# A change to a kernel

A Trainium2 kernel in raw Bass. Each change is traced through the code before it is run; then its result is given, and at the end why.

## The inputs

From the reference program:

~~~python
kernel_name = 'mk_metaformer_d1_conv_nchw1024_r4_504821'
~~~

The reference program's inputs, by name, type and shape:

~~~text
x: float32 [8, 256, 16, 16]
L0_conv_w1: float32 [8, 8]
L0_conv_b1: float32 [8]
L0_conv_gn_gamma: float32 [8]
L0_conv_gn_beta: float32 [8]
L0_conv_w_dw: float32 [8, 1, 3, 3]
L0_conv_b_dw: float32 [8]
L0_conv_w_pw: float32 [8, 8]
L0_conv_b_pw: float32 [8]
L0_conv_w_fp: float32 [8, 8]
L0_conv_b_fp: float32 [8]
L0_ffn_Wg: float32 [256, 8]
L0_ffn_W1: float32 [8, 256, 1024]
L0_ffn_b1: float32 [8, 1024]
L0_ffn_W2: float32 [8, 1024, 256]
L0_ffn_b2: float32 [8, 256]
~~~

## The kernel

This version passes the check below. Parts that the changes do not touch are left out, as marked.

~~~python
from contextlib import ExitStack
import numpy as np
import concourse.bass as bass
from concourse import mybir
ALU = mybir.AluOpType
ACT = mybir.ActivationFunctionType
AX_X = mybir.AxisListType.X
F32 = mybir.dt.float32
F16 = mybir.dt.float16
I32 = mybir.dt.int32
U32 = mybir.dt.uint32
U8 = mybir.dt.uint8
P = 128
B, C, H, W = 8, 256, 16, 16
PX = H * W
NTOK = B * PX
NBLK = NTOK // P
CG = 8
# ... lines 19 to 24 left out
TAPS = 3
E, F, TOP_K = 8, 1024, 2
DC, FC = C // P, F // P
SLOTS_MOST = NTOK * TOP_K
TILES = SLOTS_MOST // P + E - 1
TCOL = TILES + 1
TROWS = NTOK + P
EPS_C, EPS_G = 1e-6, 1e-5
XS, WS, HS, GS = 64.0, 256.0, 16.0, 16384.0
LOW = -3e38
# ... lines 35 to 51 stand in the diff
TINY = 1e-30
def _columns(widths):
    at, out = 0, {}
    for name, n in widths:
        out[name] = slice(at, at + n)
        at += n
    return out, at
CONST, NCONST = _columns([("ident", P), ("blocks", P), ("resize", H), ("own", CG),
                          ("tiles", TCOL), ("before", E * E), ("steps", NBLK), ("token", NBLK), ("rev", E),
                          ("spare", 1), ("minusrow", 1), ("spread", P), ("dft", DC * NMIX)])
C16, NC16 = _columns([("ident", P), ("earlier", P), ("ones", P), ("bias", P), ("iota", P), ("tiles", TCOL)])
PAR, NPAR = _columns([("w1", CG), ("wpw", CG), ("wdw", 9), ("b1", 1), ("gamma", 1), ("beta", 1),
                      ("bdw", 1), ("bpw", 1), ("bfp", 1), ("betarow", CG), ("wfp", CG * CG),
                      ("bpwrow", P), ("wg", HALVES * E), ("b1e", E * FC)])
def build(nc, x_tok, const, const16, params, w1, w2, b2, out):
    with ExitStack() as ctx:
        def sb(name, shape, dt=F32):
            return ctx.enter_context(nc.sbuf_tensor(name, shape, dt))
        def sem(name):
            return ctx.enter_context(nc.semaphore(name))
# ... lines 72 to 74 left out
        late = wt[:, EARLY * EXPERT:].bitcast(F32)
# ... lines 76 to 88 left out
        xt = sb("xt", [P, NBLK, C])
        fb = sb("fb", [P, 6144])
        cst = sb("cst", [P, NCONST])
        c16 = sb("c16", [P, NC16], F16)
        par = sb("par", [P, NPAR])
        b2t = sb("b2t", [P, NBIAS, C])
        b1t = sb("b1t", [P, NBIAS, FC])
        perm = sb("perm", [P, E], U32)
        def view(at, n, dt=F32):
            v = fb[:, at:at + n]
            return v if dt is F32 else v.bitcast(dt)
        tapw = view(1024, TAPS * 96).rearrange("p (k m) -> p k m", m=96)
        coefw = view(1312, 4 * P).rearrange("p (t m) -> p t m", m=P)
        shifted = [view(at, 512) for at in (1824, 2336, 0, 512)]
        rf = view(2848, 2 * 512).rearrange("p (s n) -> p s n", s=2)
        xc = rf
        sq = view(3872, 2 * 2 * NF).rearrange("p (s n) -> p s n", s=2)
# ... lines 106 to 119 stand in the diff
        hhi = view(3584, F, F16).rearrange("p (s n) -> p s n", s=2)
        hlo = view(4608, F, F16).rearrange("p (s n) -> p s n", s=2)
        yb = view(5632, 2 * C).rearrange("p (s n) -> p s n", s=2)
        bn6 = sb("bn6", [P, NBLK, 6])
# ... lines 124 to 129 left out
        eps_c, eps_g = eps[:, 0:1], eps[:, 1:2]
# ... lines 131 to 153 left out
        tmv = sb("tmv", [P, NBLK, 2])
        trs = sb("trs", [P, NBLK])
        trs64 = sb("trs64", [P, NBLK])
        lg = sb("lg", [P, NBLK, E])
        best = sb("best", [P, 2, NBLK])
        sgl = sb("sgl", [P, NBLK, E])
        sel16 = sb("sel16", [P, NBLK, E], F16)
# ... lines 161 to 172 stand in the diff
        gates = sb("gates", [P, TCOL])
        found = sb("found", [P, TCOL])
        ps = ctx.enter_context(nc.psum_tensor("ps", [P, 8, 512], F32))
        QB, WB = [6, 7], [0, 1]
        xT_ps = ps[:, 0, 0:256].bitcast(F16)
# ... lines 178 to 183 left out
        stg_in = [sem(f"stg_in{i}") for i in range(NSTG)]
        bias_in = [sem(f"bias_in{i}") for i in range(NBIAS)]
        perm_done = sem("perm_done")
        spare_set = sem("spare_set")
        t_out = sem("t_out")
# ... lines 189 to 191 left out
        lo_done = sem("lo_done")
        dve_step = sem("dve_step")
# ... lines 194 to 200 left out
        var_t = sem("var_t")
        dev_t = sem("dev_t")
# ... lines 203 to 224 left out
        map_done = sem("map_done")
        sig_done = sem("sig_done")
        z_done = sem("z_done")
        zt_done = sem("zt_done")
# ... lines 229 to 235 stand in the diff
        logit_done = sem("logit_done")
        sigl_done = sem("sigl_done")
        sel_done = sem("sel_done")
        prefix_mm = sem("prefix_mm")
        pay_done = sem("pay_done")
        hot_done = sem("hot_done")
        table_mm = sem("table_mm")
        table_done = sem("table_done")
        spare_zero = sem("spare_zero")
        g_in = [sem(f"g_in{i}") for i in range(UNROLL)]
        add_out = sem("add_out")
        xT_mm = sem("xT_mm")
        xT_done = sem("xT_done")
# ... lines 249 to 255 left out
        def quarter(h, part):
            at, q = h // QUARTERS * EXPERT, h % QUARTERS
            if q < DC:
                return wt[:, at + part * PIECE + q * F:at + part * PIECE + (q + 1) * F]
# ... lines 260 to 267 stand in the diff
            piece = stg[:, h % NSTG, :]
            return piece if h % QUARTERS < DC else piece.rearrange("p (f d) -> p f d", d=C)
        w1_dram = w1.rearrange("e (c p) f -> e p c f", p=P)
        w2_dram = w2.rearrange("e (c p) d -> e p c d", p=P)
        out_rows = out[0:NTOK, :].rearrange("(k p) c -> p k c", p=P)
# ... lines 273 to 275 left out
        cc = lambda name: cst[:, CONST[name]]
# ... lines 277 to 279 left out
        def _(sp):
            sp.dma_start(x_t := xt[:, 0:4, :], x_dram[:, 0:4, :]).then_inc(x_in[0], 16)
            sp.dma_start(par[:, :], params).then_inc(const_in, 16)
            sp.dma_start(cst[:, :], const).then_inc(const_in, 16)
            sp.dma_start(c16[:, :], const16).then_inc(const_in, 16)
            for q in range(1, 4):
                sp.dma_start(xt[:, 4 * q:4 * q + 4, :], x_dram[:, 4 * q:4 * q + 4, :]).then_inc(x_in[q], 16)
            sp.wait_ge(spare_zero, 1)
            sp.dma_start(xn_rows[NTOK:TROWS, :], zrow).then_inc(spare_set, 16)
# ... lines 289 to 337 stand in the diff
                for h in quarters_at(n):
                    if h + NSTG < NQ:
                        load(h + NSTG)
            sp.wait_ge(add_out, 16 * TILES)
        @block.gpsimd
        def _(pool):
            nc.gpsimd.memset(late[:, NBLK * C:NBLK * C + NT * PAD * PAD], 0.0).then_inc(pad_zero, 1)
# ... lines 345 to 349 left out
            def rows_lo(b):
                for k in (2 * b, 2 * b + 1):
                    pool.wait_ge(xhi_done, k + 1)
                    g.tensor_tensor(out=xrow[:, k, C:2 * C], in0=xn[:, k, :], in1=xrow[:, k, 0:C],
                                    op=ALU.subtract).then_inc(xlo_done, 1)
            for b in range(POOL_PADS):
# ... lines 356 to 363 stand in the diff
                    pool.wait_ge(padded, POOL_PADS)
                    pool.wait_ge(tr_copied, B)
                g.tensor_tensor(
                    out=gated[:, t].rearrange("p (h w) -> p h w", w=W), in0=xln_pad[:, t, 1:1 + H, 1:1 + W],
                    in1=sg[:, t, 0:H].unsqueeze(2).broadcast_to([P, H, W]), op=ALU.mult).then_inc(gate_row, 1)
# ... lines 369 to 373 left out
            for u in range(NT // 2):
# ... lines 375 to 378 left out
                for s in range(2):
                    t = 2 * u + s
                    g.tensor_tensor(
                        out=rf[:, u % 2, s * PX:(s + 1) * PX].rearrange("p (i j) -> p i j", j=W),
                        in0=cc("resize").unsqueeze(2).broadcast_to([P, H, W]),
                        in1=fm[:, t, :].unsqueeze(1).broadcast_to([P, H, W]), op=ALU.mult).then_inc(rf_done, 1)
            for b in range(B):
# ... lines 386 to 392 stand in the diff
                if i >= UNROLL:
                    pool.wait_ge(xT_mm, i - (UNROLL - 1))
                nc.gpsimd.indirect_dma_start(
                    out=xg[:, g, :], out_offset=None, in_=xn_rows,
# ... lines 397 to 409 stand in the diff
                    add(i - LEAD)
                if i + LEAD < TILES:
                    gather(i + LEAD)
        @block.scalar
        def _(act):
            def split_hi(h):
                act.wait_ge(stg_in[h % NSTG], 16 * (h // NSTG + 1))
                nc.scalar.activation(quarter(h, 0), staged(h), ACT.Copy, scale=WS).then_inc(hi_done, 1)
            def deviation(dst, var, eps, done):
                nc.scalar.activation(dst, var, ACT.Sqrt, bias=eps[:, 0:1]).then_inc(done, 1)
# ... lines 420 to 442 left out
            def shift(u):
# ... lines 444 to 446 left out
                for r in range(TAPS):
                    q = slice(32 * r, 32 * r + 32)
                    src, dst, n = max(r - 1, 0), max(1 - r, 0), H - abs(r - 1)
# ... lines 450 to 464 left out
            shift(2)
            act.wait_ge(mag_done, NT)
            nc.scalar.activation(mag, mag, ACT.Sqrt).then_inc(root_done, 1)
# ... lines 468 to 473 stand in the diff
                    if t == 0:
                        act.wait_ge(coef_done, 5)
                    if t >= 2:
                        act.wait_ge(z_done, t - 1)
# ... lines 478 to 513 stand in the diff
                if n >= 2:
                    act.wait_ge(h_done, n - 1)
                for f in range(FC):
                    a = nc.scalar.activation(hid[:, s, f * P:(f + 1) * P], h_ps(s)[:, f * P:(f + 1) * P],
                                             ACT.Gelu_apprx_tanh, bias=b1t[:, n % NBIAS, f:f + 1],
# ... lines 519 to 521 left out
        def _(pe):
# ... lines 523 to 530 left out
            def x_logits(b):
# ... lines 532 to 534 left out
                for k in range(2):
                    o = (2 * b + k) * E
                    for a in range(HALVES):
                        m = pe.matmul(ps[:, 7, o:o + E], xc[:, b % 2, a * PX + k * P:a * PX + (k + 1) * P],
                                      wgc[:, a, :], start=(b == 0 and k == 0 and a == 0), stop=(a == HALVES - 1),
                                      skip_group_check=True)
# ... lines 541 to 602 left out
            def back(b):
                if b == 0:
                    pe.wait_ge(gate_sig, 2)
                if b >= 2:
                    pe.wait_ge(t_done, b - 1)
# ... lines 608 to 632 left out
            pe.matmul(pre[:, 0:NBLK, :], before16, sel16[:, :, :], start=True, stop=False, skip_group_check=True)
            for k in range(NBLK):
                n = NBLK - k
                m = pe.matmul(pre[:, k + 1:NBLK + 1, :], ones16,
# ... lines 637 to 655 stand in the diff
            expert = [pe.alloc_register(f"expert{n}") for n in range(UNROLL)]
            def load_expert(n):
                pe.reg_load(expert[n % UNROLL], texp[0:1, n:n + 1])
            def piece(e, at, n):
                return wbytes[:, bass.ds(e * (2 * EXPERT) + 2 * at, 2 * n)].bitcast(F16)
# ... lines 661 to 681 stand in the diff
                        hi = piece(e1, c * F + f * P, P)
                        lo = piece(e1, PIECE + c * F + f * P, P)
                        pe.matmul(dst, hi, xT[:, s, c * P:(c + 1) * P], start=(c == 0 and f % 4 == 0), stop=False,
                                  skip_group_check=True)
                        pe.matmul(dst, hi, xT[:, s, (2 + c) * P:(3 + c) * P], start=False, stop=False,
                                  skip_group_check=True)
                        m = pe.matmul(dst, lo, xT[:, s, c * P:(c + 1) * P], start=False, stop=(c == DC - 1),
                                      skip_group_check=True)
                        if (f, c) == (FC - 1, DC - 1):
                            m.then_inc(l1_mm, 1)
                    if two:
                        w = piece(e2, 2 * PIECE + f * 2 * C, 2 * C)
                        hi = piece(e2, 2 * PIECE + f * 2 * C, C)
                        pe.matmul(y_ps(s), hhi[:, s, f * P:(f + 1) * P], w, start=(f == 0), stop=False)
                        m = pe.matmul(y_ps(s)[:, 0:C], hlo[:, s, f * P:(f + 1) * P], hi, start=False,
# ... lines 697 to 710 stand in the diff
            v = nc.vector
            steps = [0]
            def link(ins):
                steps[0] += 1
                ins.then_inc(dve_step, 1)
                dve.wait_ge(dve_step, steps[0])
            def split_lo(h):
                dve.wait_ge(hi_done, h + 1)
                v.scalar_tensor_tensor(out=quarter(h, 1), in0=staged(h), scalar=WS, in1=quarter(h, 0),
                                       op0=ALU.mult, op1=ALU.subtract).then_inc(lo_done, 1)
# ... lines 721 to 725 left out
            v.memset(eps_g, EPS_G).then_inc(eps_set, 1)
            v.memset(ones_row[:, :], 1.0)
            v.memset(w1d[:, :], 1.0 / C).then_inc(small_ready, 1)
            def stats_c(b):
                if b % 2 == 0:
                    dve.wait_ge(x_in[b // 2], 16)
                for k in (2 * b, 2 * b + 1):
                    ins = v.bn_stats(bn6[:, k, :], xt[:, k, :])
                link(ins)
                for k in (2 * b, 2 * b + 1):
                    ins = v.bn_aggr(mv[:, k, :], bn6[:, k, :])
                ins.then_inc(var_c, 1)
            def norm_c(b):
                dve.wait_ge(dev_c, b + 1)
                link(v.reciprocal(rstd[:, 2 * b:2 * b + 2], dev[:, 2 * b:2 * b + 2]))
                for k in (2 * b, 2 * b + 1):
                    ins = v.tensor_scalar(xln_tok[:, k, :], xt[:, k, :], mv[:, k, 0:1], rstd[:, k:k + 1],
                                          ALU.subtract, ALU.mult)
                ins.then_inc(ln_done, 1)
            def power(t):
# ... lines 746 to 748 left out
                v.scalar_tensor_tensor(out=mag[:, t, :], in0=sq[:, t % 2, 0:NF], scalar=TINY, in1=sq[:, t % 2, NF:2 * NF],
                                       op0=ALU.max, op1=ALU.add).then_inc(mag_done, 1)
# ... lines 751 to 756 left out
            key, key_top = tot[:, 0:E], tot[:, E:2 * E]
            s1row, e1, m1 = prow[:, 0:CG], prow[:, 2 * CG:3 * CG], pcol[:, 0:1]
            link(v.tensor_reduce(out=m1, in_=par[:, PAR["betarow"]], axis=AX_X, op=ALU.max))
            v.tensor_scalar(prow[:, CG:2 * CG], par[:, PAR["betarow"]], m1, None, ALU.subtract).then_inc(exp_in, 1)
# ... lines 761 to 773 left out
            v.memset(tapw, 0.0).then_inc(dve_step, 1)
            steps[0] += 1
            dve.wait_ge(dve_step, steps[0])
            group = cc("blocks")[:, 0:P:CG]
            for k in range(TAPS * TAPS):
                ins = v.tensor_scalar(tapw[:, k % TAPS, k // TAPS * 32:k // TAPS * 32 + P // CG], group,
                                      pcol[:, 5 + k:6 + k], None, ALU.mult)
            ins.then_inc(tapw_done, 1)
            dve.wait_ge(small_mm, 1)
            for a in range(HALVES):
                v.tensor_tensor(out=wgc[:, a, :], in0=par[:, PAR["wg"].start + a * E:PAR["wg"].start + (a + 1) * E],
# ... lines 785 to 793 stand in the diff
            for b in range(2, B):
                if b + 1 < B:
                    stats_c(b + 1)
# ... lines 797 to 806 left out
            dve.wait_ge(tr_copied, B)
# ... lines 808 to 811 left out
            for n, c in ((0, W - 1), (1, 0)):
                v.tensor_copy(q3[:, :, 1, n:n + 1], rc[:, :, H + c:H + c + 1])
                for d, r in ((0, H - 1), (2, 0)):
                    ins = v.tensor_tensor(out=q3[:, :, d, n:n + 1], in0=rc[:, :, H + c:H + c + 1],
# ... lines 816 to 824 left out
            v.tensor_scalar(dwm[:, :], dwm[:, :], 1.0 / PX, col("bdw"), ALU.mult, ALU.add).then_inc(small_ready, 1)
# ... lines 826 to 852 left out
            for t in range(NT):
                ins = v.bn_aggr(gmv[:, t, :], gbn6[:, t, :])
# ... lines 855 to 864 left out
            v.tensor_scalar(bterm[:, :], bterm[:, :], pcol[:, 15:16], None, ALU.add).then_inc(small_ready, 1)
            def weigh(t):
                if t >= 4:
                    dve.wait_ge(map_done, t // 2 - 1)
                v.tensor_scalar(coefw[:, t % 4, :], cc("blocks"), coef[:, t:t + 1], None, ALU.mult).then_inc(coef_done, 1)
            dve.wait_ge(dve_step, steps[0])
# ... lines 871 to 873 left out
            v.tensor_reduce(out=fm[:, :, :], in_=mag.rearrange("p t (i j) -> p t i j", j=KW), axis=AX_X,
                            op=ALU.add).then_inc(fm_done, 1)
            dve.wait_ge(small_mm, 4)
            v.tensor_scalar(bias[:, :], ps[:, 5, 288:288 + NT], col("bfp"), None, ALU.add).then_inc(coef_done, 1)
# ... lines 878 to 881 left out
            def add_x(b):
                dve.wait_ge(zt_done, b + 1)
                v.tensor_tensor(out=xt[:, 2 * b:2 * b + 2, :], in0=ps[:, 2 + b % 2, :].rearrange("p (k c) -> p k c", c=C),
                                in1=xt[:, 2 * b:2 * b + 2, :], op=ALU.add).then_inc(t_done, 1)
            def stats_t(b):
                dve.wait_ge(t_done, b + 1)
                for k in (2 * b, 2 * b + 1):
                    ins = v.bn_stats(bn6[:, k, :], xt[:, k, :])
                link(ins)
# ... lines 891 to 899 stand in the diff
                                       op0=ALU.mult, op1=ALU.mult).then_inc(trs_done, 1)
            for b in range(B + 2):
                if b < B:
                    apply_gate(2 * b)
                    apply_gate(2 * b + 1)
# ... lines 905 to 913 stand in the diff
            spread = lambda x: x.unsqueeze(2).broadcast_to([P, NBLK, E])
            rev = cc("rev").unsqueeze(1).broadcast_to([P, NBLK, E])
            source = lg
            for a in range(TOP_K):
                link(v.tensor_reduce(out=best[:, 0, :], in_=source[:, :, :], axis=AX_X, op=ALU.max))
# ... lines 919 to 922 left out
                if a == 0:
                    source = rest
                    v.scalar_tensor_tensor(out=rest[:, :, :], in0=pick[:, 0], scalar=LOW, in1=lg[:, :, :],
                                           op0=ALU.mult, op1=ALU.add).then_inc(logit_done, 1)
                    dve.wait_ge(logit_done, 1)
# ... lines 928 to 940 stand in the diff
                                 in1=key.unsqueeze(2).broadcast_to([P, E, E]), op=ALU.is_gt))
            low = view(2176 + E * NBLK, E * E).rearrange("p (e j) -> p e j", j=E)
            v.max(out=key_top, in_=key).then_inc(dve_step, 1)
            steps[0] += 1
            link(v.scalar_tensor_tensor(out=low, in0=ahead, scalar=float(P),
# ... lines 946 to 1002 stand in the diff
                if n >= 2:
                    dve.wait_ge(l2_mm, n - 1)
                v.tensor_scalar(hhi[:, s, :], hid[:, s, :], HS, None, ALU.mult).then_inc(hhi_done, 1)
                dve.wait_ge(hhi_done, n + 1)
                v.scalar_tensor_tensor(out=hlo[:, s, :], in0=hid[:, s, :], scalar=HS, in1=hhi[:, s, :],
                                       op0=ALU.mult, op1=ALU.subtract).then_inc(h_done, 1)
            def scaled(n):
                s = n % 2
                dve.wait_ge(l2_mm, n + 1)
                dve.wait_ge(bias_in[n % NBIAS], 32 * (n // NBIAS + 1))
                if n >= 2:
                    dve.wait_ge(add_out, 16 * n - 16)
                v.scalar_tensor_tensor(out=yb[:, s, :], in0=b2t[:, n % NBIAS, :], scalar=WS * HS, in1=y_ps(s)[:, C:2 * C],
                                       op0=ALU.mult, op1=ALU.add).then_inc(ylo_done, 1)
# ... lines 1017 to 1035 stand in the diff
    p = np.arange(P)
    c = np.zeros((P, NCONST), np.float32)
    c[:, CONST["ident"]] = np.eye(P)
    c[:, CONST["blocks"]] = p[:, None] // CG == p[None, :] // CG
# ... lines 1040 to 1046 left out
    c[:, CONST["tiles"]] = np.arange(TCOL)
# ... lines 1048 to 1069 left out
    h[:, C16["tiles"]] = np.arange(TCOL)
# ... lines 1071 to 1082 left out
    for name, key in (("b1", "b1"), ("gamma", "gn_gamma"), ("beta", "gn_beta"), ("bdw", "b_dw"), ("bpw", "b_pw"), ("bfp", "b_fp")):
# ... lines 1084 to 1104 left out
~~~

## The check

Each version is built for the chip and then run in the instruction-level simulator with its race detector on. The run must end, and the outputs must be finite and agree with the reference within bounds. A version can fail by a data race, a semaphore race, a deadlock, NaN or inf, wrong values, a read of memory that it has not written, or a refusal by the build. The simulator fills memory that was never written with NaN and refuses most reads of bytes that still belong to an earlier tile.

## Change 1, to the kernel above

~~~diff
--- before.py
+++ after.py
@@ -35,17 +35,17 @@
 PIECE = DC * F
 EXPERT = 4 * PIECE
 EARLY = 4
-FIRST = SLOTS_MOST // P // E
+PLACE_FROM = [0] + [1 + -(-(SLOTS_MOST // P - 1) * p // (E - 1)) for p in range(E - 1)]
 QUARTERS = 4
 NQ = E * QUARTERS
 QF = F * DC // 2
 NSTG = 4
-QUARTERS_FIRST = QUARTERS
-QUARTERS_AHEAD = QUARTERS + 1
+QUARTERS_EARLY = QUARTERS + DC
 UNROLL = 4
 LEAD = 3
 NBIAS = 4
-LATE_ROWS = B - 2
+ROWS_AT = [0, 3, B - 1, B]
+AHEAD = 4096.0
 MULTIPLES = 1.5 * P * 2 ** 23
 DVE_GATES = 12
 POOL_PADS = 6
@@ -106,14 +106,13 @@
         sig = view(4448, 2 * PX).rearrange("p (s n) -> p s n", s=2)
         def place(n, at, size):
             return wt[:, n * EXPERT + at:n * EXPERT + at + size]
-        hot = place(1, 0, 2 * NBLK * P).rearrange("p (a r k) -> p a r k", a=TOP_K, k=NBLK)
-        by_row = place(1, 2 * NBLK * P, NBLK * P).rearrange("p (r k) -> p r k", k=NBLK)
-        by_tile = place(1, 3 * NBLK * P, 2 * NBLK * TCOL).rearrange("p (i q) -> p i q", q=2 * NBLK)
-        xn = place(2, 0, EXPERT).bitcast(F32).rearrange("p (k n) -> p k n", n=C)
+        xn = place(1, 0, EXPERT).bitcast(F32).rearrange("p (k n) -> p k n", n=C)
+        hot = place(2, 0, 2 * NBLK * P).rearrange("p (q r) -> p q r", r=P)
+        first = place(2, 2 * NBLK * P, NBLK * P).rearrange("p (k r) -> p k r", r=P)
         xrow = place(3, 0, EXPERT).rearrange("p (k n) -> p k n", n=2 * C)
         eq = view(1152, NBLK * E).rearrange("p (k e) -> p k e", e=E)
         rest = view(1280, NBLK * E).rearrange("p (k e) -> p k e", e=E)
-        pay = view(2400, 2 * NBLK * 4 * TCOL // 2, F16).rearrange("p (v i q) -> p v i q", v=4, i=TCOL)
+        pay = late[:, 0:2560].bitcast(F16).rearrange("p (q v i) -> p q v i", v=4, i=TCOL)
         xg = view(0, UNROLL * C, F16).rearrange("p (s n) -> p s n", s=UNROLL)
         xT = view(1024, 512, F16).rearrange("p (s n) -> p s n", s=2)
         hid = view(1536, 2 * F).rearrange("p (s n) -> p s n", s=2)
@@ -161,12 +160,15 @@
         cnt = sb("cnt", [P, E])
         tcnt = sb("tcnt", [P, 3, E])
         slot = sb("slot", [P, NBLK, E])
-        pick = view(1664, 2 * NBLK * E).rearrange("p (a k e) -> p a k e", a=2, k=NBLK)
+        pick, picked = [late[:, at:at + 2 * NBLK * E].rearrange("p (a k e) -> p a k e", a=2, k=NBLK) for at in (2880, 3136)]
         psum_pick = sb("picked", [P, 2, 2, NBLK])
         shift64 = sb("shift64", [P, NBLK])
         place16 = sb("place16", [P, 4, 2, NBLK], F16)
-        tok16 = sb("tok16", [P, 2, NBLK], F16)
-        texpf = view(1920, TCOL * E).rearrange("p (i e) -> p i e", e=E)
+        keybase = sb("keybase", [P, E])
+        steps_of = view(4960, E * NBLK).rearrange("p (e k) -> p e k", k=NBLK)
+        lowest = view(5088, NBLK)
+        near, tile_of, minus_row = [view(at, 2 * NBLK).rearrange("p (a k) -> p a k", a=2) for at in (5104, 5136, 5168)]
+        texpf = late[:, 2560:2560 + TCOL * E].rearrange("p (i e) -> p i e", e=E)
         texpc = sb("texpc", [P, TCOL])
         texp = sb("texp", [P, TCOL], I32)
         idx = sb("idx", [P, TCOL], I32)
@@ -229,7 +231,8 @@
         t_done = sem("t_done")
         xn_done = sem("xn_done")
         trs_done = sem("trs_done")
-        tables_set = sem("tables_set")
+        first_done = sem("first_done")
+        texp_done = sem("texp_done")
         xhi_done = sem("xhi_done")
         xlo_done = sem("xlo_done")
         logit_mm = sem("logit_mm")
@@ -260,8 +263,8 @@
             at += 2 * PIECE + (q - DC) * 2 * QF
             return wt[:, at:at + 2 * QF].rearrange("p (f v d) -> p f v d", v=2, d=C)[:, :, part, :]
         def quarters_at(n):
-            first = QUARTERS_FIRST if n == 0 else n + QUARTERS_AHEAD
-            return range(first, min(n + QUARTERS_AHEAD + 1, NQ))
+            ahead = [4, 7, 8] + list(range(10, NQ + 1))
+            return range(ahead[n], ahead[n + 1]) if n + 1 < len(ahead) else range(0)
         def slot_of(u):
             return u if u < 4 else u % 2
         def staged(h):
@@ -289,49 +292,61 @@
             sp.dma_start(out[NTOK:TROWS, :], zrow.bitcast(F32)).then_inc(spare_set, 16)
             place, expert = sp.alloc_register("place"), sp.alloc_register("expert")
             def load(h):
-                if h % QUARTERS == 0:
-                    sp.reg_load(expert, perm[0:1, h // QUARTERS:h // QUARTERS + 1].bitcast(I32))
-                e = sp.snap(expert, min_val=0, max_val=E - 1)
+                if h < QUARTERS:
+                    at = slice(0, 1)
+                else:
+                    if h % QUARTERS == 0:
+                        sp.reg_load(expert, perm[0:1, h // QUARTERS:h // QUARTERS + 1].bitcast(I32))
+                    at = bass.ds(sp.snap(expert, min_val=0, max_val=E - 1), 1)
                 if h >= NSTG:
                     sp.wait_ge(lo_done, h - NSTG + 1)
                 q = h % QUARTERS
                 if q < DC:
-                    src = w1_dram[bass.ds(e, 1), :, q, :].rearrange("e p f -> (e p) f")
+                    src = w1_dram[at, :, q, :].rearrange("e p f -> (e p) f")
                 else:
                     n = FC // 2
-                    src = w2_dram[bass.ds(e, 1), :, (q - DC) * n:(q - DC + 1) * n, :].rearrange("e p c d -> (e p) c d")
+                    src = w2_dram[at, :, (q - DC) * n:(q - DC + 1) * n, :].rearrange("e p c d -> (e p) c d")
                 sp.dma_start(staged(h), src).then_inc(stg_in[h % NSTG], 16)
             tile_place, tile_expert = sp.alloc_register("tile_place"), sp.alloc_register("tile_expert")
             def biases(i):
-                sp.reg_load(tile_place, texp[0:1, i:i + 1])
-                at = sp.snap(tile_place, min_val=0, max_val=E - 1)
-                sp.reg_load(tile_expert, perm[0:1, bass.ds(at, 1)].bitcast(I32))
-                e = sp.snap(tile_expert, min_val=0, max_val=E - 1)
+                if i == 0:
+                    b1_at, b2_at = slice(PAR["b1e"].start, PAR["b1e"].start + FC), slice(0, C)
+                else:
+                    sp.reg_load(tile_place, texp[0:1, i:i + 1])
+                    at = sp.snap(tile_place, min_val=0, max_val=E - 1)
+                    sp.reg_load(tile_expert, perm[0:1, bass.ds(at, 1)].bitcast(I32))
+                    e = sp.snap(tile_expert, min_val=0, max_val=E - 1)
+                    b1_at, b2_at = bass.ds(e * FC + PAR["b1e"].start, FC), bass.ds(e * C, C)
                 if i >= NBIAS:
                     sp.wait_ge(y_done, i - NBIAS + 1)
-                sp.dma_start(b1t[:, i % NBIAS, :], params[:, bass.ds(e * FC + PAR["b1e"].start, FC)])\
-                    .then_inc(bias_in[i % NBIAS], 16)
-                sp.dma_start(b2t[:, i % NBIAS, :], b2[0:1, bass.ds(e * C, C)].broadcast_to([P, C]))\
-                    .then_inc(bias_in[i % NBIAS], 16)
+                sp.dma_start(b1t[:, i % NBIAS, :], params[:, b1_at]).then_inc(bias_in[i % NBIAS], 16)
+                sp.dma_start(b2t[:, i % NBIAS, :], b2[0:1, b2_at].broadcast_to([P, C])).then_inc(bias_in[i % NBIAS], 16)
             def rows_out(b):
                 sp.wait_ge(xhi_done, 2 * b + 2)
                 sp.wait_ge(xlo_done, 2 * b + 2)
                 sp.dma_start(xn_dram[:, 2 * b:2 * b + 2, :], xrow[:, 2 * b:2 * b + 2, :]).then_inc(xn_out, 16)
-            for b in range(B):
+            for h in range(QUARTERS):
+                load(h)
+            biases(0)
+            for b in range(B - 1):
                 sp.wait_ge(t_done, b + 1)
                 sp.dma_start(out_rows[:, 2 * b:2 * b + 2, :], xt[:, 2 * b:2 * b + 2, :]).then_inc(t_out, 16)
-            for b in range(B - NSTG + 1):
+            for b in range(B - 3):
                 rows_out(b)
+            sp.wait_ge(t_done, B)
+            sp.dma_start(out_rows[:, 2 * B - 2:2 * B, :], xt[:, 2 * B - 2:2 * B, :]).then_inc(t_out, 16)
             sp.wait_ge(perm_done, 1)
-            for h in range(NSTG):
+            for h in range(QUARTERS, QUARTERS_EARLY):
                 load(h)
-                if h + 1 < NSTG:
-                    rows_out(B - NSTG + 1 + h)
-            sp.wait_ge(table_done, 2)
-            for i in range(NBIAS):
+            for b in range(B - 3, B):
+                rows_out(b)
+            for h in range(QUARTERS_EARLY, 2 * QUARTERS):
+                load(h)
+            sp.wait_ge(texp_done, 1)
+            for i in range(1, NBIAS):
                 biases(i)
-            for h in range(NSTG, quarters_at(0)[-1] + NSTG + 1):
-                load(h)
+            for h in quarters_at(0):
+                load(h + NSTG)
             for n in range(1, TILES):
                 if n + NBIAS - 1 < TILES:
                     biases(n + NBIAS - 1)
@@ -356,8 +371,6 @@
                 pool.wait_ge(tr_copied, b + 1)
                 g.tensor_copy(inner(2 * b, 2), xc[:, b % 2, :].rearrange("p (t h w) -> p t h w", t=2, w=W))\
                     .then_inc(padded, 1)
-            g.tensor_scalar(by_row, c16[:, C16["iota"]].unsqueeze(2).broadcast_to([P, P, NBLK]), -1.0, 0.0,
-                            ALU.mult, ALU.add).then_inc(tables_set, 1)
             for t in range(NT):
                 pool.wait_ge(gate_sig, t // CG + 1)
                 if t == 0:
@@ -386,7 +399,6 @@
                 rows_lo(b)
             pool.wait_ge(table_done, 1)
             pool.wait_ge(spare_set, 32)
-            pool.wait_ge(t_out, 16 * B)
             pool.wait_ge(xn_out, 16 * B)
             def gather(i):
                 g = i % UNROLL
@@ -397,13 +409,14 @@
                     in_offset=bass.IndirectOffsetOnAxis(ap=idx[:, i:i + 1].bitcast(U32), axis=0),
                 ).then_inc(g_in[g], 16)
             def add(i):
+                pool.wait_ge(t_out, 16 * B)
                 if i > 0:
                     pool.wait_ge(add_out, 16 * i)
                 pool.wait_ge(y_done, i + 1)
                 nc.gpsimd.indirect_dma_start(
                     out=out, out_offset=bass.IndirectOffsetOnAxis(ap=idx[:, i:i + 1].bitcast(U32), axis=0),
                     in_=yb[:, i % 2, :], in_offset=None, compute_op=ALU.add).then_inc(add_out, 16)
-            for i in range(LEAD):
+            for i in range(1, LEAD):
                 gather(i)
             for i in range(TILES + LEAD):
                 if i >= LEAD:
@@ -468,6 +481,8 @@
             shift(3)
             act.wait_ge(var_g, 1)
             deviation(grs[:, :], gmv[:, :, 1], eps_g, dev_g)
+            for h in range(DC):
+                split_hi(h)
             def sigmoids(u):
                 act.wait_ge(map_done, u + 1)
                 for t in (2 * u, 2 * u + 1):
@@ -478,36 +493,42 @@
                     nc.scalar.activation(sig[:, t % 2, :], ps[:, WB[u % 2], (t % 2) * PX:(t % 2 + 1) * PX],
                                          ACT.Sigmoid, bias=bias[:, t:t + 1]).then_inc(sig_done, 1)
             def rows_hi(b):
-                act.wait_ge(trs_done, 1 if b < LATE_ROWS else 2)
+                act.wait_ge(trs_done, 1 + (b >= ROWS_AT[1]) + (b >= ROWS_AT[2]))
                 for k in (2 * b, 2 * b + 1):
                     nc.scalar.activation(xn[:, k, :], xt[:, k, :], ACT.Identity, bias=shift64[:, k:k + 1],
                                          scale=trs64[:, k:k + 1]).then_inc(xn_done, 1)
                 for k in (2 * b, 2 * b + 1):
                     act.wait_ge(xn_done, k + 1)
                     nc.scalar.activation(xrow[:, k, 0:C], xn[:, k, :], ACT.Copy).then_inc(xhi_done, 1)
-            def deviations(b, n):
-                act.wait_ge(var_t, b + n)
-                deviation(trs[:, 2 * b:2 * (b + n)], tmv[:, 2 * b:2 * (b + n), 1], eps_g, dev_t)
+            def deviations(part):
+                b, end = ROWS_AT[part:part + 2]
+                act.wait_ge(var_t, end)
+                deviation(trs[:, 2 * b:2 * end], tmv[:, 2 * b:2 * end, 1], eps_g, dev_t)
             for u in range(B):
                 sigmoids(u)
                 if u in (0, 1, 4, 5):
                     shift(u + 4 if u < 2 else u + 2)
-            deviations(0, LATE_ROWS)
-            for b in range(LATE_ROWS - 1):
+                if DC <= u < QUARTERS:
+                    split_hi(u)
+                if u == B - 3:
+                    deviations(0)
+                if B - 3 <= u < B - 1:
+                    rows_hi(u - B + 3)
+            deviations(1)
+            for b in range(2, B - 1):
                 rows_hi(b)
-            deviations(LATE_ROWS, B - LATE_ROWS)
-            for b in range(LATE_ROWS - 1, B):
-                rows_hi(b)
+            deviations(2)
+            rows_hi(B - 1)
             act.wait_ge(logit_done, 2)
             nc.scalar.activation(sgl[:, :, :], lg[:, :, :], ACT.Sigmoid).then_inc(sigl_done, 1)
-            for h in range(QUARTERS_FIRST):
-                split_hi(h)
             nc.scalar.activation(scrap[:, :], eps_c, ACT.Gelu_apprx_tanh)
             for n in range(TILES):
                 s = n % 2
-                if n == 0:
-                    act.wait_ge(table_mm, 2)
                 for h in quarters_at(n):
+                    if h == QUARTERS:
+                        act.wait_ge(xlo_done, NBLK)
+                    if h == 2 * QUARTERS:
+                        act.wait_ge(table_mm, 2)
                     split_hi(h)
                 act.wait_ge(bias_in[n % NBIAS], 32 * (n // NBIAS + 1))
                 act.wait_ge(l1_mm, n + 1)
@@ -637,19 +658,26 @@
                               sel16[:, k:k + 1, :].broadcast_to([P, n, E]), start=False, stop=(k == NBLK - 1),
                               skip_group_check=True)
             m.then_inc(prefix_mm, 1)
-            def table(v, bank):
+            for k in range(NBLK):
+                if k % 4 == 0:
+                    pe.wait_ge(first_done, k // 4 + 1)
+                pe.wait_ge(xlo_done, k + 1)
+                for c in range(4):
+                    m = pe.matmul(ps[:, 0, c * P:(c + 1) * P], xrow[:, k, c * P:(c + 1) * P], first[:, k, :],
+                                  start=(k == 0 and c == 0), stop=(k == NBLK - 1), skip_group_check=True)
+            m.then_inc(xT_mm, 1)
+            def table(v, n, bank):
                 for k in range(2 * NBLK):
                     if k % NBLK == 0:
-                        pe.wait_ge(hot_done, k // NBLK + 1 if v == 0 else 3)
-                    m = pe.matmul(ps[:, bank, 0:2 * TCOL], hot[:, k // NBLK, :, k % NBLK], pay[:, v:v + 2, :, k],
+                        pe.wait_ge(hot_done, k // NBLK + 1 if v == 1 else 3)
+                    m = pe.matmul(ps[:, bank, 0:n * TCOL], hot[:, k, :], pay[:, k, v:v + n, :].rearrange("p v i -> p (v i)"),
                                   start=(k == 0), stop=(k == 2 * NBLK - 1))
                 m.then_inc(table_mm, 1)
-            table(0, 7)
-            pe.wait_ge(table_done, 2)
+            table(1, 1, 7)
             ident16 = c16[:, C16["ident"]]
             def turn(n):
                 g = n % UNROLL
-                pe.wait_ge(g_in[g], 16 * (n // UNROLL) + 16)
+                pe.wait_ge(g_in[g], 16 * (n // UNROLL + (g > 0)))
                 for c in range(4):
                     m = pe.transpose(xT_ps[:, c * P:(c + 1) * P], xg[:, g, c * P:(c + 1) * P], ident16)
                 m.then_inc(xT_mm, 1)
@@ -661,21 +689,25 @@
             def step(n):
                 s = n % 2
                 one, two = n < TILES, n >= 2
-                if n % FIRST == 0 and n < FIRST * E:
-                    pe.wait_ge(lo_done, QUARTERS * (n // FIRST + 1))
-                if one:
+                for p in range(E):
+                    if n == PLACE_FROM[p]:
+                        pe.wait_ge(lo_done, QUARTERS_EARLY if p == 1 else QUARTERS * (p + 1))
+                if n == PLACE_FROM[1] + 2:
+                    pe.wait_ge(lo_done, 2 * QUARTERS)
+                e1 = e2 = 0
+                if one and n > 0:
                     e1 = pe.snap(expert[n % UNROLL], min_val=0, max_val=E - 1)
-                if two:
+                if n > 2:
                     e2 = pe.snap(expert[(n - 2) % UNROLL], min_val=0, max_val=E - 1)
                 if n < 2:
                     pe.wait_ge(xT_done, n + 1)
                 else:
                     pe.wait_ge(h_done, n - 1)
                 for f in range(FC):
-                    for c in range(DC if one else 0):
+                    for c in range(DC if one and n > 0 else 0):
                         pe.lower_ap(piece(e1, c * F + f * P + P - 1, 1))
                         pe.lower_ap(piece(e1, PIECE + c * F + f * P + P - 1, 1))
-                    if two:
+                    if n > 2:
                         pe.lower_ap(piece(e2, 2 * PIECE + f * 2 * C, 2 * C))
                     for c in range(DC if one else 0):
                         dst = h_ps(s)[:, f * P:(f + 1) * P]
@@ -697,14 +729,17 @@
                                       stop=(f == FC - 1))
                         if f == FC - 1:
                             m.then_inc(l2_mm, 1)
-                    if f == 1 and n + 1 < TILES:
+                    if f == 1 and 1 <= n < TILES - 1:
                         turn(n + 1)
-                    if f == FC // 2 and n + 1 < TILES:
+                    if f == FC // 2 and 1 <= n < TILES - 1:
                         load_expert(n + 1)
-            turn(0)
-            load_expert(0)
-            table(2, 6)
+                if n == 0:
+                    pe.wait_ge(texp_done, 1)
+                    load_expert(1)
+                    turn(1)
             for n in range(TILES + 2):
+                if n == 2:
+                    table(2, 2, 6)
                 step(n)
         @block.vector
         def _(dve):
@@ -785,9 +820,10 @@
                                 in1=ps[:, 5, 0:E], op=ALU.subtract)
             diag(w1d[:, :], par[:, PAR["w1"]]).then_inc(small_ready, 1)
             diag(wpwd[:, :], par[:, PAR["wpw"]])
-            v.tensor_copy(tok16[:, :, :], cc("token").unsqueeze(1).broadcast_to([P, TOP_K, NBLK]))
-            v.tensor_scalar(by_tile, c16[:, C16["tiles"]].unsqueeze(2).broadcast_to([P, TCOL, 2 * NBLK]), float(P), None,
-                            ALU.mult)
+            v.tensor_copy(steps_of[:, :, :], cc("steps").unsqueeze(1).broadcast_to([P, E, NBLK]))
+            link(v.tensor_scalar(keybase[:, :], cc("rev"), float(E), AHEAD, ALU.is_ge, ALU.mult))
+            v.tensor_tensor(out=keybase[:, :], in0=keybase[:, :], in1=cc("rev"), op=ALU.add)
+            v.memset(steps_of[:, 0, 0:1], -1.0)
             link(v.tensor_reduce(out=prow[:, 5 * CG:6 * CG], in_=par[:, PAR["wfp"]].rearrange("p (o c) -> p o c", c=CG),
                                  axis=AX_X, op=ALU.add))
             diag(wfpd[:, :], prow[:, 5 * CG:6 * CG])
@@ -891,9 +927,9 @@
                 for k in (2 * b, 2 * b + 1):
                     ins = v.bn_aggr(tmv[:, k, :], bn6[:, k, :])
                 ins.then_inc(var_t, 1)
-            def invert(b, n):
-                dve.wait_ge(dev_t, 1 if b == 0 else 2)
-                at = slice(2 * b, 2 * (b + n))
+            def invert(part):
+                dve.wait_ge(dev_t, part + 1)
+                at = slice(2 * ROWS_AT[part], 2 * ROWS_AT[part + 1])
                 link(v.reciprocal(trs[:, at], trs[:, at]))
                 link(v.tensor_scalar(trs64[:, at], trs[:, at], XS, None, ALU.mult))
                 v.scalar_tensor_tensor(out=shift64[:, at], in0=tmv[:, at, 0], scalar=-1.0, in1=trs64[:, at],
@@ -905,9 +941,14 @@
                 if b + 2 < B:
                     weigh(2 * b + 4)
                     weigh(2 * b + 5)
+                if b < QUARTERS:
+                    split_lo(b)
                 if 2 <= b <= B:
                     add_x(b - 2)
                     stats_t(b - 2)
+                if b == B - 3:
+                    invert(0)
+            invert(1)
             dve.wait_ge(logit_mm, 1)
             link(v.tensor_tensor(out=lg[:, :, :], in0=ps[:, 4, 0:NBLK * E].rearrange("p (k e) -> p k e", e=E),
                                  in1=xlg[:, :, :], op=ALU.add))
@@ -928,13 +969,12 @@
             v.tensor_tensor(out=sel16[:, :, :], in0=pick[:, 0], in1=pick[:, 1], op=ALU.add).then_inc(sel_done, 1)
             add_x(B - 1)
             stats_t(B - 1)
-            invert(0, LATE_ROWS)
             dve.wait_ge(prefix_mm, 1)
             over = view(2176, E * NBLK).rearrange("p (e k) -> p e k", k=NBLK)
             link(v.tensor_tensor(out=over, in0=ps[:, 5, NBLK * E:(NBLK + 1) * E].unsqueeze(2).broadcast_to([P, E, NBLK]),
-                                 in1=cc("steps").unsqueeze(1).broadcast_to([P, E, NBLK]), op=ALU.is_gt))
+                                 in1=steps_of[:, :, :], op=ALU.is_gt))
             link(v.tensor_reduce(out=tcnt[:, 0, :], in_=over, axis=AX_X, op=ALU.add))
-            link(v.scalar_tensor_tensor(out=key, in0=tcnt[:, 0, :], scalar=float(E), in1=cc("rev"),
+            link(v.scalar_tensor_tensor(out=key, in0=tcnt[:, 0, :], scalar=float(E), in1=keybase[:, :],
                                         op0=ALU.mult, op1=ALU.add))
             ahead = bn6[:, :, :].rearrange("p k a -> p (k a)")[:, 0:E * E].rearrange("p (e j) -> p e j", j=E)
             link(v.tensor_tensor(out=ahead, in0=key.unsqueeze(1).broadcast_to([P, E, E]),
@@ -946,57 +986,69 @@
                                         in1=tcnt[:, 0, :].unsqueeze(1).broadcast_to([P, E, E]), op0=ALU.mult, op1=ALU.mult))
             v.max_index(out=perm[:, :], in_max=key_top, in_values=key).then_inc(perm_done, 1)
             link(v.tensor_reduce(out=tcnt[:, 1, :], in_=low, axis=AX_X, op=ALU.add))
+            v.scalar_tensor_tensor(out=tcnt[:, 2, :], in0=tcnt[:, 1, :], scalar=1.0 / P, in1=tcnt[:, 0, :],
+                                   op0=ALU.mult, op1=ALU.add)
             link(v.tensor_tensor(out=slot[:, :, :], in0=ps[:, 5, 0:NBLK * E].rearrange("p (k e) -> p k e", e=E),
                                  in1=tcnt[:, 1, :].unsqueeze(1).broadcast_to([P, NBLK, E]), op=ALU.add))
-            picked = view(1152, 2 * NBLK * E).rearrange("p (a k e) -> p a k e", a=2, k=NBLK)
             def choose(dst, src):
                 link(v.tensor_tensor(out=picked, in0=pick, in1=src.unsqueeze(1).broadcast_to([P, TOP_K, NBLK, E]),
                                      op=ALU.mult))
                 link(v.tensor_reduce(out=dst, in_=picked, axis=AX_X, op=ALU.add))
             choose(psum_pick[:, 0], slot[:, :, :])
-            link(v.tensor_scalar(found[:, 0:2 * NBLK].rearrange("p (a k) -> p a k", a=TOP_K), psum_pick[:, 0],
-                                 -(P - 1) / 2, MULTIPLES, ALU.add, ALU.add))
-            near = found[:, 0:2 * NBLK].rearrange("p (a k) -> p a k", a=TOP_K)
-            v.tensor_scalar(place16[:, 1], near, MULTIPLES, None, ALU.subtract)
-            link(v.scalar_tensor_tensor(out=place16[:, 0], in0=near, scalar=MULTIPLES, in1=psum_pick[:, 0],
+            slots = psum_pick[:, 0]
+            link(v.tensor_tensor(out=lowest[:, :], in0=slots[:, 0], in1=slots[:, 1], op=ALU.min))
+            iota16, tiles16 = c16[:, C16["iota"]], c16[:, C16["tiles"]]
+            v.tensor_scalar(near[:, :, :], slots, -(P - 1) / 2, MULTIPLES, ALU.add, ALU.add).then_inc(dve_step, 1)
+            steps[0] += 1
+            for k in range(NBLK):
+                ins = v.tensor_scalar(first[:, k, :], iota16, lowest[:, k:k + 1], None, ALU.is_equal)
+                if k % 4 == 3:
+                    ins.then_inc(first_done, 1)
+            dve.wait_ge(dve_step, steps[0])
+            v.tensor_scalar(tile_of[:, :, :], near[:, :, :], MULTIPLES, 1.0 / P, ALU.subtract, ALU.mult)
+            link(v.scalar_tensor_tensor(out=minus_row[:, :, :], in0=near[:, :, :], scalar=MULTIPLES, in1=slots,
                                         op0=ALU.subtract, op1=ALU.subtract))
-            flat = lambda x: x.rearrange("p a k -> p (a k)")
-            over_tiles = lambda x: flat(x).unsqueeze(1).broadcast_to([P, TCOL, 2 * NBLK])
-            dve.wait_ge(tables_set, 1)
-            link(v.tensor_tensor(out=pay[:, 0], in0=by_tile, in1=over_tiles(place16[:, 1]), op=ALU.is_equal))
-            v.tensor_tensor(out=pay[:, 1], in0=pay[:, 0], in1=over_tiles(tok16[:, :, :]), op=ALU.mult)
             for a in range(TOP_K):
-                v.tensor_tensor(out=hot[:, a], in0=by_row, in1=place16[:, 0, a].unsqueeze(1).broadcast_to([P, P, NBLK]),
-                                op=ALU.is_equal).then_inc(hot_done, 1)
-            invert(LATE_ROWS, B - LATE_ROWS)
-            dve.wait_ge(table_mm, 1)
-            link(v.tensor_scalar(found[:, :], ps[:, 7, TCOL:2 * TCOL], cc("spare"), None, ALU.add))
-            v.scalar_tensor_tensor(out=idx[:, :], in0=ps[:, 7, 0:TCOL], scalar=cc("minusrow"), in1=found[:, :],
-                                   op0=ALU.mult, op1=ALU.add).then_inc(table_done, 1)
-            link(v.scalar_tensor_tensor(out=tcnt[:, 2, :], in0=tcnt[:, 1, :], scalar=1.0 / P, in1=tcnt[:, 0, :],
-                                        op0=ALU.mult, op1=ALU.add))
-            link(v.tensor_tensor(out=texpf[:, :, :], in0=cc("tiles").unsqueeze(2).broadcast_to([P, TCOL, E]),
-                                 in1=tcnt[:, 2, :].unsqueeze(1).broadcast_to([P, TCOL, E]), op=ALU.is_ge))
-            link(v.tensor_reduce(out=texpc[:, :], in_=texpf[:, :, :], axis=AX_X, op=ALU.add))
-            v.tensor_scalar(texp[:, :], texpc[:, :], float(E - 1), None, ALU.min).then_inc(table_done, 1)
-            v.tensor_tensor(out=lg[:, :, :], in0=lg[:, :, :], in1=trs[:, :].unsqueeze(2).broadcast_to([P, NBLK, E]),
-                            op=ALU.mult).then_inc(logit_done, 1)
-            for h in range(QUARTERS_FIRST):
-                split_lo(h)
-            dve.wait_ge(sigl_done, 1)
-            choose(psum_pick[:, 1], sgl[:, :, :])
-            link(v.tensor_scalar(place16[:, 2], psum_pick[:, 1], GS, None, ALU.mult))
-            link(v.scalar_tensor_tensor(out=place16[:, 3], in0=psum_pick[:, 1], scalar=GS, in1=place16[:, 2],
-                                        op0=ALU.mult, op1=ALU.subtract))
-            for n in (2, 3):
-                ins = v.tensor_tensor(out=pay[:, n], in0=pay[:, 0], in1=over_tiles(place16[:, n]), op=ALU.mult)
-            ins.then_inc(hot_done, 1)
+                for k in range(NBLK):
+                    q = a * NBLK + k
+                    v.tensor_scalar(hot[:, q, :], iota16, minus_row[:, a, k:k + 1], 0.0, ALU.add, ALU.is_equal)
+                    ins = v.tensor_scalar(pay[:, q, 1, :], tiles16, tile_of[:, a, k:k + 1], cc("token")[:, k:k + 1],
+                                          ALU.is_equal, ALU.mult)
+                ins.then_inc(hot_done, 1)
+                if a == 0:
+                    invert(2)
             def rows_T(n):
                 s = n % 2
                 dve.wait_ge(xT_mm, n + 1)
                 if n >= 2:
                     dve.wait_ge(l1_mm, n - 1)
-                v.tensor_copy(xT[:, s, :], xT_ps).then_inc(xT_done, 1)
+                v.tensor_copy(xT[:, s, :], ps[:, 0, :] if n == 0 else xT_ps).then_inc(xT_done, 1)
+            rows_T(0)
+            dve.wait_ge(table_mm, 1)
+            link(v.scalar_tensor_tensor(out=found[:, :], in0=ps[:, 7, 0:TCOL], scalar=0.0,
+                                        in1=cc("minusrow").broadcast_to([P, TCOL]), op0=ALU.is_lt, op1=ALU.mult))
+            v.scalar_tensor_tensor(out=idx[:, :], in0=ps[:, 7, 0:TCOL], scalar=cc("spare"), in1=found[:, :],
+                                   op0=ALU.add, op1=ALU.add).then_inc(table_done, 1)
+            link(v.tensor_tensor(out=texpf[:, :, :], in0=cc("tiles").unsqueeze(2).broadcast_to([P, TCOL, E]),
+                                 in1=tcnt[:, 2, :].unsqueeze(1).broadcast_to([P, TCOL, E]), op=ALU.is_ge))
+            link(v.tensor_reduce(out=texpc[:, :], in_=texpf[:, :, :], axis=AX_X, op=ALU.add))
+            v.tensor_scalar(texp[:, :], texpc[:, :], float(E - 1), None, ALU.min).then_inc(texp_done, 1)
+            v.tensor_tensor(out=lg[:, :, :], in0=lg[:, :, :], in1=trs[:, :].unsqueeze(2).broadcast_to([P, NBLK, E]),
+                            op=ALU.mult).then_inc(logit_done, 1)
+            for h in range(QUARTERS, QUARTERS_EARLY):
+                split_lo(h)
+            dve.wait_ge(sigl_done, 1)
+            choose(psum_pick[:, 1], sgl[:, :, :])
+            v.tensor_copy(place16[:, 1], tile_of[:, :, :])
+            link(v.tensor_scalar(place16[:, 2], psum_pick[:, 1], GS, None, ALU.mult))
+            link(v.scalar_tensor_tensor(out=place16[:, 3], in0=psum_pick[:, 1], scalar=GS, in1=place16[:, 2],
+                                        op0=ALU.mult, op1=ALU.subtract))
+            over_tiles = lambda n: place16[:, n].rearrange("p a k -> p (a k)").unsqueeze(2).broadcast_to([P, 2 * NBLK, TCOL])
+            link(v.tensor_tensor(out=pay[:, :, 0, :], in0=tiles16.unsqueeze(1).broadcast_to([P, 2 * NBLK, TCOL]),
+                                 in1=over_tiles(1), op=ALU.is_equal))
+            for n in (2, 3):
+                ins = v.tensor_tensor(out=pay[:, :, n, :], in0=pay[:, :, 0, :], in1=over_tiles(n), op=ALU.mult)
+            ins.then_inc(hot_done, 1)
             def halves(n):
                 s = n % 2
                 dve.wait_ge(gelu_done, n + 1)
@@ -1017,19 +1069,20 @@
                 dve.wait_ge(ylo_done, n + 1)
                 v.tensor_tensor_reduce(out=yb[:, s, :], in0=y_ps(s)[:, 0:C], in1=yb[:, s, :], scale=gates[:, n:n + 1],
                                        scalar=0.0, op0=ALU.add, op1=ALU.add, accum_out=s2c[:, 0:1]).then_inc(y_done, 1)
-            rows_T(0)
-            dve.wait_ge(table_mm, 2)
-            unscale = 1.0 / (GS * WS * HS)
-            link(v.tensor_scalar(gates[:, :], ps[:, 6, 0:TCOL], unscale, None, ALU.mult))
-            link(v.scalar_tensor_tensor(out=gates[:, :], in0=ps[:, 6, TCOL:2 * TCOL], scalar=unscale, in1=gates[:, :],
-                                        op0=ALU.mult, op1=ALU.add))
             for n in range(TILES + 2):
+                if n == 2:
+                    dve.wait_ge(table_mm, 2)
+                    unscale = 1.0 / (GS * WS * HS)
+                    link(v.tensor_scalar(gates[:, :], ps[:, 6, 0:TCOL], unscale, None, ALU.mult))
+                    link(v.scalar_tensor_tensor(out=gates[:, :], in0=ps[:, 6, TCOL:2 * TCOL], scalar=unscale,
+                                                in1=gates[:, :], op0=ALU.mult, op1=ALU.add))
                 if n + 1 < TILES:
                     rows_T(n + 1)
                 if 1 <= n <= TILES:
                     halves(n - 1)
                 for h in quarters_at(n):
-                    split_lo(h)
+                    if h >= QUARTERS_EARLY:
+                        split_lo(h)
                 if n >= 2:
                     scaled(n - 2)
 def _constants():
~~~

### Trace

1. The diff in order.
- Constants: `PLACE_FROM`, `QUARTERS_EARLY` = 6, `ROWS_AT` = [0,3,7,8], `AHEAD`.
- Views: `xn` to place 1, `hot` and new `first` in place 2, `pay`/`texpf`/`pick`/`picked` in `late`, `steps_of`..`minus_row` in `fb`.
- Semaphores: `first_done` and `texp_done` replace `tables_set`.
- `quarters_at`: new schedule.
- SP: quarters 0..3 and bias 0 load statically and early.
- Pool: `by_row` goes, the `t_out` wait moves into `add`, gathers start at 1.
- ACT: early `split_hi`, three-part deviations.
- PE: tile 0's xT by one-hot matmul into bank 0, split tables, registers from tile 1.
- DVE: `keybase`, new hot/pay, gates at n == 2.

2. Sizes: EXPERT 8192, TILES 39, TCOL 40. `pay` is 32*4*40 = 5120 fp16, exactly `late[:, 0:2560]`; `texpf` ends at 2880, `pick` at 3136, `picked` at 3392. `hot` plus `first` fill 6144 of 8192. `steps_of` is 4960..5088, just past `sig` (4448..4960), and the small views end at 5200, inside `hlo` (4608..5632), which DVE itself first writes in `halves(0)`, after their last reads. SBUF growth is 32 bytes per partition less `tok16`.

3. Does anything overwrite `pick` before `choose(psum_pick[:, 1], ...)`? ACT's gelu(0) can already write `hid` (1536..3584) then, but `pick` and `picked` have left that range. Quarter 16, the first over `late`, comes at n = 9, and `if h == 2 * QUARTERS: act.wait_ge(table_mm, 2)` precedes it. Earlier tenants of `late` were partly declared in omitted lines; a conv user of words 2880..3392 might correspond to channel tiles 11..13, and `add_x(6)` has already waited for `zt_done` 7 before `pick` is written.

4. Is place 0 really expert 0? `keybase` adds 4096 where `rev` >= 8. The one-hot selection with `rev` works with 8..1; the constant's line is omitted. `steps_of[:, 0, 0:1] = -1` makes `over` true once even at count 0, so expert 0 owns at least one tile. The worst total is 1 + 38 = 39, equal to TILES.

5. `first` compares `iota16` with the smaller slot. Slots below 128 belong only to expert 0, whose tile 0 occupies 0..127; other experts start at 128 or later. The result [channel, row] equals the old transpose, one product each, exact in fp16. Only `k == 0 and c == 0` starts; the Trainium skill's PSUM page says a start clears the whole bank's bits, so the other three column groups overwrite first and then add. This is the legal idiom.

6. Bank 0 order: the last ACT sigmoid reads precede the apply/zt/add chain and `sel_done`. `turn(1)` overwrites bank 0 only after step 0's `xT_done` 1, incremented by the copy that read it. Closed by that wait.

7. Index algebra: `found` = (sum < 0) * minusrow; idx = sum + spare + found. It needs token constants negative, as with id - 2048, spare = 2048 + p, minusrow = -p; that also fits the old formula and fp16 exactness. The constants are omitted, but the names agree. `tile_of` and `token` are both fp32 pointer scalars, so they share a dtype as the skill's VectorE page demands.

8. `quarters_at`: ahead = [4,7,8,10,...,32], 26 entries. n=0: 4,5,6; n=1: 7; n=2: 8,9; n=3: 10; n=24: 31; n=25: empty. `PLACE_FROM` = [0,1,6,10,15,19,24,28]. With one tile for expert 0, 31 blocks over seven experts give a largest of at least 5, so place 2 starts at 6 or later. Waits: step 6 needs `lo_done` 12, met at DVE n=4; step 28 needs 32, met at n=24. Step 1 waits for 6 (w1 only), step 3 for 8, when tile 1's w2 is first used.

9. Can SP block the loads? At its n=1 it waits `y_done` 1 before loading 11. DVE makes that in n=2 and needs only quarters 8, 9, issued before; quarter 11 is used at n=4. At n=2 it waits `y_done` 2, from DVE n=3, for quarters 12, 13 used at n=5, 6. No cycle.

10. ACT/DVE handshake: `deviations(0)` at u=5 needs `var_t` 3, from DVE b=4; `invert(0)` at b=5 needs `dev_t` 1; `rows_hi(0)` follows with `trs_done` 1. ACT has already run `sigmoids(5)`, which DVE b=5 needs. `deviations(1)` needs 7 from b=8, `deviations(2)` needs 8 before `prefix_mm`. PE's wait for `xlo_done` 16 leads back to `invert(2)`, which lies before `rows_T(0)`. No cycle. `split_lo(2)` needs ACT u=2, whose sigmoids need gates of b=1. Runs.

11. Gathers: tile 0 skips slot 0. `turn(4)` waits 16*(1+0) = 16, `turn(1)` 16, `turn(5)` 32; `gather(4)` waits `xT_mm` 1, which tile 0's matmul supplies. The counts agree. `e1` for tile 0 and `e2` at step 2 are literal 0; the register of tile 1 loads after `texp_done`. `add` still waits all of `t_out`.

12. Overwrites: quarter 4 lands on `xn` after `xlo_done` 16; quarter 8 on `hot`/`first` after table 2; quarter 12 on `xrow` at n=5, behind gathers that waited `xn_out`. Place 0 is now written during the conv phase; its earlier users, if any, are omitted.

13. PSUM banks 6 and 7: DVE now reads bank 7 while step 0 may run, and bank 6 (gates at n == 2) while step 2 may run, because step 2 waits only `h_done` 1 from DVE n=1. A clash with these two steps needs `h_ps(0)` to use 7 or 6, or `y_ps(0)` to be 6. Those definitions are omitted. With xT in bank 0, h in 1..4 and y in 5, 6, step 3's `h_done` 2 follows the gates read and closes it. Nothing printed shows the other layout.

14. Weighing: counts, places and deadlock paths close. The riskiest new access is the gates read of bank 6 beside step 2; step 3's `pe.wait_ge(h_done, n - 1)` closes it if bank 6 is `y_ps(1)`. A pass is the forecast, with an unordered PSUM access the main doubt.

Verdict before the run: it passes the check (chance of passing: 70 in 100).

### Result

The version passed the check. It also gave the right result on a Trainium2 chip.

## Why change 1 passed

A near version produced NaN or inf:

~~~text
NonfiniteError: place16 has 29 nonfinite elements, 0.7080078125%
~~~

From that version to this one:

~~~diff
--- before.py
+++ after.py
@@ -161,5 +161,5 @@
         tcnt = sb("tcnt", [P, 3, E])
         slot = sb("slot", [P, NBLK, E])
-        pick = view(1664, 2 * NBLK * E).rearrange("p (a k e) -> p a k e", a=2, k=NBLK)
+        pick, picked = [late[:, at:at + 2 * NBLK * E].rearrange("p (a k e) -> p a k e", a=2, k=NBLK) for at in (2880, 3136)]
         psum_pick = sb("picked", [P, 2, 2, NBLK])
         shift64 = sb("shift64", [P, NBLK])
@@ -991,5 +991,4 @@
             link(v.tensor_tensor(out=slot[:, :, :], in0=ps[:, 5, 0:NBLK * E].rearrange("p (k e) -> p k e", e=E),
                                  in1=tcnt[:, 1, :].unsqueeze(1).broadcast_to([P, NBLK, E]), op=ALU.add))
-            picked = view(1152, 2 * NBLK * E).rearrange("p (a k e) -> p a k e", a=2, k=NBLK)
             def choose(dst, src):
                 link(v.tensor_tensor(out=picked, in0=pick, in1=src.unsqueeze(1).broadcast_to([P, TOP_K, NBLK, E]),
~~~

The easiest place to break was `pick`, still needed by `choose(psum_pick[:, 1], sgl[:, :, :])` after tile 0 has started. In the earlier kernel `rows_T(0)` stood after that `choose`, so `xT_done` 1, step 0 and gelu(0) came later. Now tile 0's xT comes from the `first` matmuls and `rows_T(0)` precedes it; nothing printed makes gelu(0) wait for the second `choose`.

In the near version `pick` was `view(1664, ...)`, words 1664..1920, inside `hid` slot 0 (1536..2560), which gelu(0) writes. The message fits: 29 elements at 0.7080078125% make 4096, one `place16` slice of 128 x 32. Likely that is `place16[:, 2]`: gelu values taken for one-hot entries give sums above about 4, and times `GS` = 16384 they overflow fp16. The message does not name the writer.

The line that keeps it right is `pick, picked = [late[:, at:at + 2 * NBLK * E]...for at in (2880, 3136)]`. It also takes `picked` off 1152..1408, inside `xT` (1024..1536), which step 0 may still be reading; that fault alone was not run. The first quarter into `late`, 16, comes at n = 9, after `table_mm` 2. The rule, that a buffer's place must outlive its last read, comes from the code.

The trace in hindsight. Step 3 decided it: it set gelu(0) against the second `choose` and closed it by the new place of `pick`. One phrase there is false: "`pick` and `picked` have left that range". Only `pick` was inside 1536..3584; `picked` was at 1152..1408, inside `xT`, a second overlap the step did not see. Its "channel tiles 11..13" is a guess about omitted tenants of `late`, and a wrong one: words 2880..3392 lie in token blocks 11..13 of `xln_tok`. Steps 4 and 7 rest on omitted constants, step 12 on omitted users of place 0, step 13 on omitted bank layouts. The passing run and correct chip result settle those doubts for the inputs run; the layout of banks 6 and 7 stays unprinted.

To carry over. When a change starts a pipeline's first tile earlier, list each scratch view that shares words with that tile's buffers and is read afterwards, and check that it has moved or that a wait orders it.
